# A change to a kernel

A Trainium2 kernel in raw Bass. Each change is traced through the code before it is run; then its result is given, and at the end why.

## The inputs

From the reference program:

~~~python
kernel_name = 'mk_conv_seq_d1_conv_nchw1024_6e6e71'
_drawn_inputs = setup_inputs
def setup_inputs(seed: int = 0):
    np.random.seed(seed)
    _w = jnp.asarray
    def _rec_inputs():
        import jax
        import jax.numpy as jnp
        _gk = jax.random.key(seed)
        x = -0.000125 + 0.9999 * jax.random.normal(jax.random.fold_in(_gk, 1), (32, 1024, 32, 32), jnp.float32)
        return x
    x = _rec_inputs()
    def _L0_conv_setup():
        import jax, jax.numpy as jnp
        import numpy as np
        HPLANES = 256
        def _maxpool2(x):
            B, C, H, W = x.shape
            return x.reshape(B, C, H // 2, 2, W // 2, 2).max(axis=(3, 5))
        key = jax.random.key(seed)
        ks = jax.random.split(key, 5)
        B, C, H, W = (32, 1024, 32, 32)
        hp = HPLANES
        std = 0.01
        return {'x': jax.random.normal(ks[0], (B, C, H, W), jnp.float32), 'theta_w': jax.random.normal(ks[1], (hp, C), jnp.float32) * std, 'theta_b': jnp.zeros((hp,), jnp.float32), 'phi_w': jax.random.normal(ks[2], (hp, C), jnp.float32) * std, 'phi_b': jnp.zeros((hp,), jnp.float32), 'g_w': jax.random.normal(ks[3], (hp, C), jnp.float32) * std, 'g_b': jnp.zeros((hp,), jnp.float32), 'z_w': jax.random.normal(ks[4], (C, hp), jnp.float32) * std, 'z_b': jnp.zeros((C,), jnp.float32)}
    _L0_conv_all = _L0_conv_setup()
    _L0_conv_in = {k: v for k, v in _L0_conv_all.items() if k in ('theta_w', 'theta_b', 'phi_w', 'phi_b', 'g_w', 'g_b', 'z_w', 'z_b', )}
    del _L0_conv_all
    return {
        "x": x,
        "L0_conv_theta_w": _L0_conv_in["theta_w"],
        "L0_conv_theta_b": _L0_conv_in["theta_b"],
        "L0_conv_phi_w": _L0_conv_in["phi_w"],
        "L0_conv_phi_b": _L0_conv_in["phi_b"],
        "L0_conv_g_w": _L0_conv_in["g_w"],
        "L0_conv_g_b": _L0_conv_in["g_b"],
        "L0_conv_z_w": _L0_conv_in["z_w"],
        "L0_conv_z_b": _L0_conv_in["z_b"],
    }
def setup_inputs(seed=0):
    import zlib
    import numpy as np
    out = dict(_drawn_inputs(seed))
    spreads = {'L0_conv_theta_b': (0.0, 0.8),
     'L0_conv_phi_b': (0.0, 0.8),
     'L0_conv_g_b': (0.0, 0.467),
     'L0_conv_z_b': (0.0, 0.1)}
    factors = {'L0_conv_theta_w': 8.0, 'L0_conv_phi_w': 8.0}
    for name, (base, spread) in spreads.items():
        noise = np.random.default_rng([zlib.crc32(name.encode()), seed]).standard_normal(out[name].shape)
        drawn = base * np.exp(spread * noise) if base else spread * noise
        out[name] = jnp.asarray(drawn.astype(out[name].dtype))
    for name, factor in factors.items():
        out[name] = (out[name] * factor).astype(out[name].dtype)
    return out
~~~

## The kernel

This version passes the check below.

~~~python
import concourse.bass as bass
from concourse import mybir
from contextlib import ExitStack
P = 128
Q = 32
IMAGES = 32
C = 1024
D = 256
SIDE = 32
N = SIDE * SIDE
M = N // 4
KT = C // P
DT = D // P
MT = M // P
H = N // 2
MH = M // 2
NT = H // P
HALVES = 2 * IMAGES
PERIOD = 2
FIRST = 2
TAIL = 4
TURNS = (HALVES - FIRST - TAIL) // PERIOD
CH = 4
KC = KT // CH
XB = 4
XS = 4
SCALE = float(D) ** -0.5
PIECES = 4
WP = KT * D // PIECES
THETA, PHI, G = range(3)
TH_B, PH_B, G_B, Z_B = 0, DT, 2 * DT, 3 * DT
NB = 3 * DT + KT
HI, LO = 0, 1
PRODUCTS = ((HI, HI), (HI, LO), (LO, HI))
HB = H // 2
TB = KT // 2
A11, A12, S4, A22N, S1, S2, S3 = range(7)
B11, B21, T3, B22, T1, T2, T4 = range(7)
B12 = T3
SPLITS = ((B11, T3), (T1, T4 + 1), (T3, T1))
P1, P2, P6, P5, P7, P3, P4 = range(7)
A_TOP, U_TOP, C11, V_BOT, C22, C12, C21 = range(7)
SUMS = 14
def non_local_block(nc, x, theta_wt, phi_wt, g_wt, z_wt, biases, out):
    f32 = mybir.dt.float32
    f32r = mybir.dt.float32r
    ALU = mybir.AluOpType
    ACT = mybir.ActivationFunctionType
    AX = mybir.AxisListType
    x_v = x.rearrange("b (k p) (j n) -> b j p k n", p=P, j=2)
    out_v = out.rearrange("b (k p) (j n) -> b j p k n", p=P, j=2)
    weights_dram = [w.rearrange("(c k p) d -> c p k d", c=PIECES, p=P) for w in (theta_wt, phi_wt, g_wt)]
    z_dram = z_wt.rearrange("(t p) (c n) -> c t p n", p=P, n=WP)
    with ExitStack() as ctx:
        def sb(name, shape, dt):
            return ctx.enter_context(nc.sbuf_tensor(name, shape, dt))
        def sem(name):
            return ctx.enter_context(nc.semaphore(name))
        theta = [sb(f"theta_{s}", [P, KT, D], f32r) for s in ("hi", "lo")]
        phi = [sb(f"phi_{s}", [P, KT, D], f32r) for s in ("hi", "lo")]
        gw = [sb(f"g_{s}", [P, KT, D], f32r) for s in ("hi", "lo")]
        weights = [theta, phi, gw]
        zw = [sb(f"z_{s}", [P, 7, TB * P], f32r) for s in ("hi", "lo")]
        bias = sb("bias", [P, NB], f32)
        phi_bias = sb("phi_bias", [P, DT], f32)
        xb = [sb(f"x{i}", [P, KC, H], f32) for i in range(XB)]
        xs = [[sb(f"x_split_{s}{i}", [P, KC, H], f32r) for s in ("hi", "lo")] for i in range(XS)]
        x_top = [sb(f"x_top{i}", [P, TB, H], f32) for i in range(2)]
        x_bot = sb("x_bot", [P, TB, H], f32)
        pooled = sb("pooled", [P, KT, MH], f32)
        xp = [sb(f"xp_{s}", [P, KT, M], f32r) for s in ("hi", "lo")]
        q = [sb(f"q_{s}", [P, DT, H], f32r) for s in ("hi", "lo")]
        k = [sb(f"k_{s}", [P, DT, M], f32r) for s in ("hi", "lo")]
        vt = [sb(f"vt_{s}", [P, MT, D], f32r) for s in ("hi", "lo")]
        probs = sb("probs", [P, NT, M], f32)
        negmax = sb("negmax", [P, NT], f32)
        rowsum = sb("rowsum", [P, NT], f32)
        rowinv = sb("rowinv", [P, NT], f32)
        pt_raw = sb("pt_raw", [P, MT, H], f32)
        pt = [sb(f"pt_{s}", [P, MT, H], f32r) for s in ("hi", "lo")]
        att_f = sb("att_f", [P, 8, HB], f32)
        att = [sb(f"att_{s}", [P, 7, HB], f32r) for s in ("hi", "lo")]
        bank = [ctx.enter_context(nc.psum_tensor(f"bank{i}", [P, 512], f32)) for i in range(8)]
        q_bank = bank[0:2]
        s_bank = bank[2:4]
        a_bank = bank[4:6]
        k_bank, v_bank = bank[2], bank[6]
        o_y, o_v, o_x = bank[2:4], bank[4:6], bank[6:8]
        w_loaded = [[sem(f"w_loaded{i}{p}") for p in range(PIECES)] for i in range(len(weights))]
        z_loaded = [sem(f"z_loaded{p}") for p in range(PIECES)]
        bias_loaded = sem("bias_loaded")
        x_loaded = [sem(f"x_loaded{i}") for i in range(XB)]
        top_loaded = [[sem(f"top_loaded{i}{j}") for j in range(2)] for i in range(2)]
        bot_loaded = [sem(f"bot_loaded{j}") for j in range(2)]
        top_stored = [sem(f"top_stored{i}") for i in range(2)]
        bot_stored = [sem(f"bot_stored{j}") for j in range(2)]
        top_ready = sem("top_ready")
        bot_ready = sem("bot_ready")
        w_hi = sem("w_hi")
        w_ready = sem("w_ready")
        z_sum = sem("z_sum")
        z_hi = sem("z_hi")
        z_ready = sem("z_ready")
        phi_bias_ready = sem("phi_bias_ready")
        x_hi = sem("x_hi")
        x_ready = sem("x_ready")
        x_used = sem("x_used")
        pooled_done = sem("pooled_done")
        xp_hi = sem("xp_hi")
        xp_ready = sem("xp_ready")
        q_done = sem("q_done")
        q_hi = sem("q_hi")
        q_ready = sem("q_ready")
        k_done = sem("k_done")
        k_hi = sem("k_hi")
        k_ready = sem("k_ready")
        v_done = sem("v_done")
        v_hi = sem("v_hi")
        v_ready = sem("v_ready")
        s_done = sem("s_done")
        max_ready = sem("max_ready")
        exp_done = sem("exp_done")
        inv_done = sem("inv_done")
        p_ready = sem("p_ready")
        pt_raw_done = sem("pt_raw_done")
        pt_hi = sem("pt_hi")
        pt_ready = sem("pt_ready")
        a_done = sem("a_done")
        att_copied = sem("att_copied")
        t_done = sem("t_done")
        att_hi = sem("att_hi")
        att_ready = sem("att_ready")
        o_done = sem("o_done")
        o_added = sem("o_added")
        def raw(t):
            return t.bitcast(f32)
        def flat(t):
            return t[:, :, :].rearrange("p a b -> p (a b)")
        def piece(i, p, part):
            return flat(weights[i][part])[:, p * WP:(p + 1) * WP]
        def staged(i, p):
            return (x_top[0], x_bot, x_top[1])[i][:, p, :]
        def z_sums(i):
            return flat(att_f)[:, i * WP:(i + 1) * WP]
        def steps(eng, step):
            step(0, 0)
            step(0, 1)
            with eng.Fori(0, TURNS) as turn:
                for s in range(FIRST, FIRST + PERIOD):
                    step(turn, s)
            for s in range(FIRST, FIRST + TAIL):
                step(TURNS, s)
        def exists(turn, s, ahead):
            return not isinstance(turn, int) or PERIOD * turn + s + ahead < HALVES
        def begun(turn, s, least):
            return not isinstance(turn, int) or PERIOD * turn + s >= least
        def upto(turn, s, each, more):
            return turn * (PERIOD * each) + (s * each + more)
        def image_of(turn, s, more=0):
            return turn * (PERIOD // 2) + (s // 2 + more)
        def chunk_loads(turn, s, c):
            return turn * (PERIOD * CH // XB * 16) + 16 * ((CH * s + c) // XB + 1)
        def x_chunk(s, c):
            return xb[(CH * s + c) % XB]
        def x_split(s, c):
            return xs[(CH * s + c) % XS]
        block = ctx.enter_context(nc.Block())
        @block.sync
        def _(sp):
            def load_x(turn, s, c):
                if begun(turn, s, 1):
                    if isinstance(turn, int):
                        sp.wait_ge(pooled_done, upto(turn, s, CH, c + 1 - XB))
                    sp.wait_ge(x_ready, upto(turn, s, CH, c + 1 - XB))
                sp.dma_start(x_chunk(s, c)[:, :, :], x_v[image_of(turn, s), s % 2, :, c * KC:(c + 1) * KC, :]).then_inc(
                    x_loaded[(CH * s + c) % XB], 16)
            def load_weights(i, p):
                sp.dma_start(staged(i, p).rearrange("p (k d) -> p k d", d=D), weights_dram[i][p]).then_inc(w_loaded[i][p], 16)
            def load_top(turn, s):
                if begun(turn, s, 2):
                    sp.wait_ge(top_stored[s % 2], turn * (PERIOD // 2 * 32) + 32 * (s // 2))
                else:
                    sp.wait_ge(w_ready, ((THETA, G)[s] + 1) * PIECES)
                for j in (1, 0):
                    sp.dma_start(x_top[s % 2][:, 2 * j:2 * j + 2, :], x_v[image_of(turn, s), s % 2, :, 2 * j:2 * j + 2, :]).then_inc(
                        top_loaded[s % 2][j], 16)
            def load_bot(turn, s):
                for j in range(2):
                    if begun(turn, s, 1):
                        sp.wait_ge(bot_stored[j], upto(turn, s, 16, 0))
                    else:
                        sp.wait_ge(z_ready, 7)
                    sp.dma_start(x_bot[:, 2 * j:2 * j + 2, :], x_v[image_of(turn, s), s % 2, :, TB + 2 * j:TB + 2 * j + 2, :]).then_inc(
                        bot_loaded[j], 16)
            def store_top(turn, s):
                for j in range(2):
                    sp.wait_ge(o_added, upto(turn, s, SUMS, 2 * C12 + j + 1))
                    sp.dma_start(out_v[image_of(turn, s), s % 2, :, 2 * j:2 * j + 2, :], x_top[s % 2][:, 2 * j:2 * j + 2, :]).then_inc(
                        top_stored[s % 2], 16)
            def store_bot(turn, s):
                for j in range(2):
                    sp.wait_ge(o_added, upto(turn, s, SUMS, 2 * C21 + j + 1))
                    sp.dma_start(out_v[image_of(turn, s), s % 2, :, TB + 2 * j:TB + 2 * j + 2, :], x_bot[:, 2 * j:2 * j + 2, :]).then_inc(
                        bot_stored[j], 16)
            for c in range(CH):
                load_weights(THETA, c)
                load_x(0, 0, c)
            for p in range(PIECES):
                load_weights(PHI, p)
            for c in range(CH):
                load_x(0, 1, c)
            for p in range(PIECES):
                load_weights(G, p)
            sp.wait_ge(w_ready, (PHI + 1) * PIECES)
            for p in range(PIECES):
                sp.dma_start(x_bot[:, p, :], z_dram[p // 2, p % 2]).then_inc(z_loaded[p], 16)
            for c in range(CH):
                load_x(0, 2, c)
            def step(turn, s):
                load_top(turn, s)
                if begun(turn, s, 1):
                    load_bot(turn, s - 1)
                if exists(turn, s, 3):
                    for c in range(CH - 1):
                        load_x(turn, s + 3, c)
                if begun(turn, s, 1):
                    store_top(turn, s - 1)
                if exists(turn, s, 3):
                    load_x(turn, s + 3, CH - 1)
                if begun(turn, s, 1):
                    store_bot(turn, s - 1)
            steps(sp, step)
            last = FIRST + TAIL - 1
            load_bot(TURNS, last)
            store_top(TURNS, last)
            store_bot(TURNS, last)
            for j in range(2):
                sp.wait_ge(top_stored[j], IMAGES * 32)
                sp.wait_ge(bot_stored[j], HALVES * 16)
        @block.scalar
        def _(act):
            act.dma_start(bias[:, :], biases).then_inc(bias_loaded, 16)
            def hi_weights(i, p):
                act.wait_ge(w_loaded[i][p], 16)
                nc.scalar.activation(piece(i, p, HI), staged(i, p), ACT.Copy,
                                     scale=SCALE if i == PHI else 1.0).then_inc(w_hi, 1)
            def hi_x(turn, s, c):
                act.wait_ge(x_loaded[(CH * s + c) % XB], chunk_loads(turn, s, c))
                if begun(turn, s, 1) or c >= XS:
                    act.wait_ge(x_used, upto(turn, s, CH, c + 1 - XS))
                nc.scalar.activation(flat(x_split(s, c)[HI]), flat(x_chunk(s, c)), ACT.Copy).then_inc(x_hi, 1)
            def hi_pooled(turn, s, source):
                act.wait_ge(pooled_done, upto(turn, s, CH, CH))
                nc.scalar.activation(xp[HI][:, :, (s % 2) * MH:(s % 2 + 1) * MH], source, ACT.Copy).then_inc(xp_hi, 1)
            def hi_q(turn, s):
                for m in range(DT):
                    if m < DT - 1:
                        act.wait_ge(q_done, upto(turn, s, DT - 1, m + 1))
                    else:
                        act.wait_ge(x_used, upto(turn, s, CH, CH))
                    nc.scalar.activation(q[HI][:, m, :], q_bank[m][:, :], ACT.Identity,
                                         bias=bias[:, TH_B + m:TH_B + m + 1]).then_inc(q_hi, 1)
            def hi_k(image):
                act.wait_ge(k_done, image + 1)
                for m in range(DT):
                    nc.scalar.activation(k[HI][:, m, :], k_bank[:, m * M:(m + 1) * M], ACT.Identity,
                                         bias=phi_bias[:, m:m + 1]).then_inc(k_hi, 1)
            def hi_v(image):
                act.wait_ge(v_done, image + 1)
                nc.scalar.activation(flat(vt[HI]), v_bank[:, :], ACT.Copy).then_inc(v_hi, 1)
            def copy_att(turn, s):
                for m in range(DT):
                    act.wait_ge(a_done, upto(turn, s, DT, m + 1))
                    nc.scalar.activation(att_f[:, m:m + 3:2, :], a_bank[m][:, :].rearrange("p (j n) -> p j n", n=HB), ACT.Identity,
                                         bias=bias[:, G_B + m:G_B + m + 1]).then_inc(att_copied, 1)
            def hi_att(turn, s, group):
                if group:
                    act.wait_ge(t_done, upto(turn, s, 4, 2 + group))
                else:
                    act.wait_ge(att_copied, upto(turn, s, DT, DT))
                a, b = SPLITS[group]
                nc.scalar.activation(att[HI][:, a:b, :], att_f[:, a:b, :], ACT.Copy).then_inc(att_hi, 1)
            def add_bias(tile, i):
                return nc.scalar.activation(tile, tile, ACT.Identity, bias=bias[:, Z_B + i:Z_B + i + 1])
            def bias_top(turn, s):
                for j in range(2):
                    act.wait_ge(top_loaded[s % 2][j], turn * (PERIOD // 2 * 16) + 16 * (s // 2 + 1))
                    for i in (2 * j, 2 * j + 1):
                        last = add_bias(x_top[s % 2][:, i, :], i)
                    last.then_inc(top_ready, 1)
            def bias_bot(turn, s):
                for j in range(2):
                    act.wait_ge(bot_loaded[j], upto(turn, s, 16, 16))
                    for i in (2 * j, 2 * j + 1):
                        last = add_bias(x_bot[:, i, :], TB + i)
                    last.then_inc(bot_ready, 1)
            def hi_z(i, source, scale=1.0):
                nc.scalar.activation(zw[HI][:, i, :], source, ACT.Copy, scale=scale).then_inc(z_hi, 1)
            for c in range(CH):
                hi_weights(THETA, c)
                hi_x(0, 0, c)
            hi_pooled(0, 0, pooled[:, :, :])
            for p in range(PIECES):
                hi_weights(PHI, p)
            hi_x(0, 1, 0)
            hi_x(0, 1, 1)
            act.wait_ge(bias_loaded, 16)
            hi_q(0, 0)
            hi_x(0, 1, 2)
            hi_x(0, 1, 3)
            hi_pooled(0, 1, pt_raw[:, :, :].rearrange("p a (b n) -> p (a b) n", n=MH))
            for p in range(PIECES):
                hi_weights(G, p)
            act.wait_ge(phi_bias_ready, 1)
            hi_k(0)
            def exps(turn, s):
                for i in range(NT):
                    if i % 2 == 0:
                        act.wait_ge(max_ready, upto(turn, s, 2, i // 2 + 1))
                    nc.scalar.activation(probs[:, i, :], s_bank[i // 2][:, (i % 2) * M:(i % 2 + 1) * M], ACT.Exp,
                                         bias=negmax[:, i:i + 1], accum_out=rowsum[:, i:i + 1]).then_inc(exp_done, 1)
            def normalize(turn, s):
                act.wait_ge(inv_done, upto(turn, s, 1, 1))
                for i in range(NT):
                    nc.scalar.activation(probs[:, i, :], probs[:, i, :], ACT.Copy, scale=rowinv[:, i:i + 1]).then_inc(p_ready, 1)
            def hi_pt(turn, s):
                act.wait_ge(pt_raw_done, upto(turn, s, P // Q, P // Q))
                nc.scalar.activation(flat(pt[HI]), flat(pt_raw), ACT.Copy).then_inc(pt_hi, 1)
            def split_z():
                for i, p in ((A11, 0), (A12, 1), (A22N, 3)):
                    act.wait_ge(z_loaded[p], 16)
                    hi_z(i, x_bot[:, p, :], -1.0 if i == A22N else 1.0)
                for n, i in enumerate((S1, S3, S2, S4)):
                    act.wait_ge(z_sum, n + 1)
                    hi_z(i, z_sums(n))
            def step_even(turn, s):
                more, next_x = exists(turn, s, 1), exists(turn, s, 2)
                behind = begun(turn, s, 1)
                exps(turn, s)
                normalize(turn, s)
                hi_v(image_of(turn, s))
                if behind:
                    hi_att(turn, s - 1, 1)
                    hi_att(turn, s - 1, 2)
                if next_x:
                    hi_x(turn, s + 2, 0)
                if behind:
                    bias_bot(turn, s - 1)
                if next_x:
                    hi_x(turn, s + 2, 1)
                bias_top(turn, s)
                hi_pt(turn, s)
                if not behind:
                    split_z()
                if next_x:
                    hi_x(turn, s + 2, 2)
                if more:
                    hi_q(turn, s + 1)
                if next_x:
                    hi_x(turn, s + 2, 3)
                    hi_pooled(turn, s + 2, pooled[:, :, :])
                if not behind:
                    act.wait_ge(z_ready, 7)
                copy_att(turn, s)
                hi_att(turn, s, 0)
            def step_odd(turn, s):
                more, next_x = exists(turn, s, 1), exists(turn, s, 2)
                exps(turn, s)
                hi_att(turn, s - 1, 1)
                normalize(turn, s)
                hi_att(turn, s - 1, 2)
                if next_x:
                    hi_x(turn, s + 2, 0)
                if next_x:
                    hi_x(turn, s + 2, 1)
                bias_bot(turn, s - 1)
                if next_x:
                    hi_pooled(turn, s + 2, pooled[:, :, :])
                    hi_x(turn, s + 2, 2)
                bias_top(turn, s)
                if more:
                    hi_q(turn, s + 1)
                if next_x:
                    hi_x(turn, s + 2, 3)
                hi_pt(turn, s)
                if more:
                    hi_k(image_of(turn, s, 1))
                copy_att(turn, s)
                hi_att(turn, s, 0)
            def step(turn, s):
                (step_even, step_odd)[s % 2](turn, s)
            steps(act, step)
            last = FIRST + TAIL - 1
            hi_att(TURNS, last, 1)
            hi_att(TURNS, last, 2)
            bias_bot(TURNS, last)
        @block.gpsimd
        def _(pool):
            def lo_x(turn, s, c):
                pool.wait_ge(x_hi, upto(turn, s, CH, c + 1))
                if begun(turn, s, 2):
                    pool.wait_ge(pooled_done, upto(turn, s, CH, c + 1))
                hi, lo = x_split(s, c)
                nc.gpsimd.tensor_tensor(flat(lo), flat(x_chunk(s, c)), raw(flat(hi)), ALU.subtract).then_inc(x_ready, 1)
            def lo_pooled(turn, s):
                ms = slice((s % 2) * MH, (s % 2 + 1) * MH)
                pool.wait_ge(xp_hi, upto(turn, s, 1, 1))
                nc.gpsimd.tensor_tensor(xp[LO][:, :, ms], pooled[:, :, :], raw(xp[HI][:, :, ms]),
                                        ALU.subtract).then_inc(xp_ready, 1)
            def lo_pt(turn, s):
                pool.wait_ge(pt_hi, upto(turn, s, 1, 1))
                nc.gpsimd.tensor_tensor(flat(pt[LO]), flat(pt_raw), raw(flat(pt[HI])), ALU.subtract).then_inc(pt_ready, 1)
            def difference(t, a, b):
                nc.gpsimd.tensor_tensor(att_f[:, t, :], att_f[:, a, :], att_f[:, b, :], ALU.subtract).then_inc(t_done, 1)
            def lo_att(turn, s, group):
                a, b = SPLITS[group]
                pool.wait_ge(att_hi, upto(turn, s, 3, group + 1))
                nc.gpsimd.tensor_tensor(att[LO][:, a:b, :], att_f[:, a:b, :], raw(att[HI][:, a:b, :]),
                                        ALU.subtract).then_inc(att_ready, 1)
            def blocks(turn, s):
                pool.wait_ge(att_copied, upto(turn, s, DT, DT))
                difference(T1, B12, B11)
                pool.wait_ge(t_done, upto(turn, s, 4, 1))
                difference(T2, B22, T1)
                lo_att(turn, s, 0)
                pool.wait_ge(t_done, upto(turn, s, 4, 2))
                difference(T4, T2, B21)
                difference(T3, B22, B12)
            for c in range(CH):
                lo_x(0, 0, c)
            lo_pooled(0, 0)
            for c in range(CH):
                lo_x(0, 1, c)
            def step(turn, s):
                next_x = exists(turn, s, 2)
                if begun(turn, s, 1):
                    lo_att(turn, s - 1, 1)
                    lo_att(turn, s - 1, 2)
                if next_x:
                    lo_x(turn, s + 2, 0)
                    lo_x(turn, s + 2, 1)
                    if s % 2:
                        lo_pooled(turn, s + 2)
                        lo_x(turn, s + 2, 2)
                        lo_x(turn, s + 2, 3)
                lo_pt(turn, s)
                if next_x and s % 2 == 0:
                    lo_x(turn, s + 2, 2)
                    lo_x(turn, s + 2, 3)
                    lo_pooled(turn, s + 2)
                blocks(turn, s)
            steps(pool, step)
            last = FIRST + TAIL - 1
            lo_att(TURNS, last, 1)
            lo_att(TURNS, last, 2)
        @block.vector
        def _(dve):
            def lo_weights(i, p):
                dve.wait_ge(w_hi, i * PIECES + p + 1)
                nc.vector.scalar_tensor_tensor(out=piece(i, p, LO), in0=staged(i, p),
                                               scalar=SCALE if i == PHI else 1.0, in1=raw(piece(i, p, HI)),
                                               op0=ALU.mult, op1=ALU.subtract).then_inc(w_ready, 1)
            def max_pool(turn, s, c, target):
                dve.wait_ge(x_loaded[(CH * s + c) % XB], chunk_loads(turn, s, c))
                squares = x_chunk(s, c)[:, :, :].rearrange("p k (r two w tow) -> p (k r) w two tow", two=2, tow=2, w=SIDE // 2)
                nc.vector.tensor_reduce(flat(target)[:, c * KC * MH:(c + 1) * KC * MH].rearrange("p (r w) -> p r w", w=SIDE // 2),
                                        squares, AX.XY, ALU.max).then_inc(pooled_done, 1)
            def lo_q(turn, s):
                for m in range(DT):
                    dve.wait_ge(q_hi, upto(turn, s, DT, m + 1))
                    nc.vector.scalar_tensor_tensor(out=q[LO][:, m, :], in0=q_bank[m][:, :],
                                                   scalar=bias[:, TH_B + m:TH_B + m + 1], in1=raw(q[HI][:, m, :]),
                                                   op0=ALU.add, op1=ALU.subtract).then_inc(q_ready, 1)
            def lo_k(image):
                dve.wait_ge(k_hi, image * DT + DT)
                for m in range(DT):
                    nc.vector.scalar_tensor_tensor(out=k[LO][:, m, :], in0=k_bank[:, m * M:(m + 1) * M],
                                                   scalar=phi_bias[:, m:m + 1], in1=raw(k[HI][:, m, :]),
                                                   op0=ALU.add, op1=ALU.subtract).then_inc(k_ready, 1)
            def lo_v(image):
                dve.wait_ge(v_hi, image + 1)
                nc.vector.tensor_tensor(flat(vt[LO]), v_bank[:, :], raw(flat(vt[HI])), ALU.subtract).then_inc(v_ready, 1)
            def transpose_probs(turn, s, b):
                if b == 0:
                    dve.wait_ge(p_ready, upto(turn, s, NT, NT))
                for a in range(P // Q):
                    src = probs[a * Q:(a + 1) * Q, :, :].rearrange("p i (t b m) -> p i t b m", t=MT, m=Q)[:, :, :, b, :]
                    dst = pt_raw[b * Q:(b + 1) * Q, :, :].rearrange("p t (i a n) -> p i t a n", i=NT, n=Q)[:, :, :, a, :]
                    last = nc.vector.transpose(dst, src)
                last.then_inc(pt_raw_done, 1)
            def add(turn, s, which):
                group, source, rows, cols = ((P1, o_x, 0, 0), (P6, o_x, 0, 1), (P2, o_y, 0, 0), (P5, o_v, 1, 1),
                                             (P7, o_x, 1, 1), (P3, o_v, 0, 1), (P4, o_x, 1, 0))[which]
                for j in range(2):
                    dve.wait_ge(o_done, upto(turn, s, SUMS, 2 * group + j + 1))
                    if which == A_TOP:
                        dve.wait_ge(top_ready, upto(turn, s, 2, j + 1))
                    elif which == C11:
                        dve.wait_ge(o_added, upto(turn, s, SUMS, 2 * A_TOP + j + 1))
                    elif which == V_BOT:
                        dve.wait_ge(bot_ready, upto(turn, s, 2, j + 1))
                    elif which == C22:
                        dve.wait_ge(o_added, upto(turn, s, SUMS, 2 * V_BOT + j + 1))
                    tiles = (x_bot if rows else x_top[s % 2])[:, 2 * j:2 * j + 2, cols * HB:(cols + 1) * HB]
                    nc.vector.tensor_tensor(tiles, source[j][:, :].rearrange("p (i n) -> p i n", n=HB), tiles,
                                            ALU.add).then_inc(o_added, 1)
            def sum_z():
                def z_block(p):
                    return x_bot[:, p, :]
                for p in range(PIECES):
                    dve.wait_ge(z_loaded[p], 16)
                nc.vector.tensor_tensor(z_sums(0), z_block(2), z_block(3), ALU.add).then_inc(z_sum, 1)
                nc.vector.tensor_tensor(z_sums(1), z_block(0), z_block(2), ALU.subtract).then_inc(z_sum, 1)
                dve.wait_ge(z_sum, 1)
                nc.vector.tensor_tensor(z_sums(2), z_sums(0), z_block(0), ALU.subtract).then_inc(z_sum, 1)
                dve.wait_ge(z_sum, 3)
                nc.vector.tensor_tensor(z_sums(3), z_block(1), z_sums(2), ALU.subtract).then_inc(z_sum, 1)
            def lo_z():
                sources = ((A11, x_bot[:, 0, :]), (A12, x_bot[:, 1, :]), (A22N, x_bot[:, 3, :]),
                           (S1, z_sums(0)), (S3, z_sums(1)), (S2, z_sums(2)), (S4, z_sums(3)))
                for n, (i, source) in enumerate(sources):
                    dve.wait_ge(z_hi, n + 1)
                    nc.vector.scalar_tensor_tensor(out=zw[LO][:, i, :], in0=source, scalar=-1.0 if i == A22N else 1.0,
                                                   in1=raw(zw[HI][:, i, :]), op0=ALU.mult, op1=ALU.subtract).then_inc(z_ready, 1)
            for c in range(CH):
                lo_weights(THETA, c)
                max_pool(0, 0, c, pooled)
            for c in range(CH):
                max_pool(0, 1, c, pt_raw)
            for p in range(PIECES):
                lo_weights(PHI, p)
            dve.wait_ge(xp_hi, 2)
            nc.vector.tensor_tensor(xp[LO][:, :, MH:], pt_raw[:, :, :].rearrange("p a (b n) -> p (a b) n", n=MH),
                                    raw(xp[HI][:, :, MH:]), ALU.subtract).then_inc(xp_ready, 1)
            dve.wait_ge(bias_loaded, 16)
            nc.vector.tensor_scalar(phi_bias[:, :], bias[:, PH_B:PH_B + DT], SCALE, None,
                                    ALU.mult).then_inc(phi_bias_ready, 1)
            lo_q(0, 0)
            for p in range(PIECES):
                lo_weights(G, p)
            dve.wait_ge(phi_bias_ready, 1)
            lo_k(0)
            def max_scores(turn, s):
                for b in range(2):
                    dve.wait_ge(s_done, upto(turn, s, 2, b + 1))
                    nc.vector.tensor_reduce(negmax[:, 2 * b:2 * b + 2], s_bank[b][:, :].rearrange("p (i m) -> p i m", m=M),
                                            AX.X, ALU.max, negate=True).then_inc(max_ready, 1)
            def invert(turn, s):
                dve.wait_ge(exp_done, upto(turn, s, NT, NT))
                nc.vector.reciprocal(rowinv[:, :], rowsum[:, :]).then_inc(inv_done, 1)
            def pool_ahead(turn, s, c):
                if exists(turn, s, 2):
                    if c == 0:
                        dve.wait_ge(xp_ready, upto(turn, s, 1, 2))
                    max_pool(turn, s + 2, c, pooled)
            def step_first(turn, s):
                max_scores(turn, s)
                pool_ahead(turn, s, 0)
                invert(turn, s)
                pool_ahead(turn, s, 1)
                lo_v(image_of(turn, s))
                for b in range(P // Q):
                    transpose_probs(turn, s, b)
                sum_z()
                pool_ahead(turn, s, 2)
                pool_ahead(turn, s, 3)
                lo_z()
                lo_q(turn, s + 1)
            def step_even(turn, s):
                max_scores(turn, s)
                pool_ahead(turn, s, 0)
                invert(turn, s)
                pool_ahead(turn, s, 1)
                lo_v(image_of(turn, s))
                transpose_probs(turn, s, 0)
                transpose_probs(turn, s, 1)
                add(turn, s - 1, A_TOP)
                transpose_probs(turn, s, 2)
                transpose_probs(turn, s, 3)
                add(turn, s - 1, U_TOP)
                add(turn, s - 1, C11)
                pool_ahead(turn, s, 2)
                add(turn, s - 1, V_BOT)
                add(turn, s - 1, C22)
                pool_ahead(turn, s, 3)
                add(turn, s - 1, C12)
                lo_q(turn, s + 1)
                add(turn, s - 1, C21)
            def step_odd(turn, s):
                max_scores(turn, s)
                pool_ahead(turn, s, 0)
                invert(turn, s)
                pool_ahead(turn, s, 1)
                add(turn, s - 1, A_TOP)
                transpose_probs(turn, s, 0)
                pool_ahead(turn, s, 2)
                pool_ahead(turn, s, 3)
                add(turn, s - 1, U_TOP)
                transpose_probs(turn, s, 1)
                add(turn, s - 1, C11)
                add(turn, s - 1, V_BOT)
                transpose_probs(turn, s, 2)
                add(turn, s - 1, C22)
                transpose_probs(turn, s, 3)
                add(turn, s - 1, C12)
                if exists(turn, s, 1):
                    lo_q(turn, s + 1)
                add(turn, s - 1, C21)
                if exists(turn, s, 1):
                    lo_k(image_of(turn, s, 1))
            def step(turn, s):
                if not begun(turn, s, 1):
                    step_first(turn, s)
                else:
                    (step_even, step_odd)[s % 2](turn, s)
            steps(dve, step)
            last = FIRST + TAIL - 1
            for which in range(7):
                add(TURNS, last, which)
        @block.tensor
        def _(pe):
            def product(dst, stationary, moving, start, stop, reopens=False):
                for n, (a, b) in enumerate(PRODUCTS):
                    last = nc.tensor.matmul(dst, stationary(a), moving(b), start=start and n == 0,
                                            stop=stop and n == len(PRODUCTS) - 1, skip_group_check=reopens)
                return last
            def project_q(turn, s, c):
                if not exists(turn, s, 0):
                    return
                pe.wait_ge(x_ready, upto(turn, s, CH, c + 1))
                for m in range(DT):
                    for i in range(KC):
                        kt = c * KC + i
                        last = product(q_bank[m][:, :], lambda a: theta[a][:, kt, m * P:(m + 1) * P],
                                       lambda b: x_split(s, c)[b][:, i, :], kt == 0, kt == KT - 1)
                    if c == CH - 1 and m < DT - 1:
                        last.then_inc(q_done, 1)
                last.then_inc(x_used, 1)
            def project_k():
                for m in range(DT):
                    for kt in range(KT):
                        last = product(k_bank[:, m * M:(m + 1) * M], lambda a: phi[a][:, kt, m * P:(m + 1) * P],
                                       lambda b: xp[b][:, kt, :], kt == 0, kt == KT - 1)
                last.then_inc(k_done, 1)
            def project_v():
                for m in range(MT):
                    for kt in range(KT):
                        last = product(v_bank[:, m * D:(m + 1) * D], lambda a: xp[a][:, kt, m * P:(m + 1) * P],
                                       lambda b: gw[b][:, kt, :], kt == 0, kt == KT - 1)
                last.then_inc(v_done, 1)
            def scores(turn, s):
                pe.wait_ge(k_ready, image_of(turn, s, 1) * DT)
                pe.wait_ge(q_ready, upto(turn, s, DT, DT))
                for i in range(NT):
                    for m in range(DT):
                        last = product(s_bank[i // 2][:, (i % 2) * M:(i % 2 + 1) * M],
                                       lambda a: q[a][:, m, i * P:(i + 1) * P], lambda b: k[b][:, m, :],
                                       m == 0, m == DT - 1)
                    if i % 2:
                        last.then_inc(s_done, 1)
            def attend(turn, s):
                pe.wait_ge(v_ready, image_of(turn, s, 1))
                pe.wait_ge(pt_ready, upto(turn, s, 1, 1))
                for m in range(DT):
                    if begun(turn, s, 1):
                        pe.wait_ge(o_added, upto(turn, s - 1, SUMS, 2 * C12 + m + 1))
                    for mt in range(MT):
                        last = product(a_bank[m][:, :], lambda a: vt[a][:, mt, m * P:(m + 1) * P],
                                       lambda b: pt[b][:, mt, :], mt == 0, mt == MT - 1)
                    last.then_inc(a_done, 1)
            def project_out(turn, s, group):
                if not begun(turn, s, 0):
                    return
                zi, bi, banks, opens = ((A11, B11, o_x, True), (A12, B21, o_y, True), (S2, T2, o_x, False),
                                        (S1, T1, o_v, True), (S3, T3, o_x, False), (S4, B22, o_v, False),
                                        (A22N, T4, o_x, False))[group]
                reads = (None, None, A_TOP, None, U_TOP, V_BOT, C22)[group]
                if group == P1:
                    pe.wait_ge(att_ready, upto(turn, s, 3, 1))
                elif group == P6:
                    pe.wait_ge(att_ready, upto(turn, s, 3, 2))
                elif group == P7:
                    pe.wait_ge(att_ready, upto(turn, s, 3, 3))
                for j in range(2):
                    if reads is not None:
                        pe.wait_ge(o_added, upto(turn, s, SUMS, 2 * reads + j + 1))
                    for i in (2 * j, 2 * j + 1):
                        last = product(banks[j][:, (i % 2) * HB:(i % 2 + 1) * HB], lambda a: zw[a][:, zi, i * P:(i + 1) * P],
                                       lambda b: att[b][:, bi, :], opens and i % 2 == 0, True, True)
                    last.then_inc(o_done, 1)
            for c in range(CH):
                pe.wait_ge(w_ready, THETA * PIECES + c + 1)
                project_q(0, 0, c)
            pe.wait_ge(w_ready, (PHI + 1) * PIECES)
            pe.wait_ge(xp_ready, 2)
            project_k()
            pe.wait_ge(w_ready, (G + 1) * PIECES)
            project_v()
            def step(turn, s):
                scores(turn, s)
                if begun(turn, s, 2):
                    pe.wait_ge(o_added, upto(turn, s - 1, SUMS, 0))
                if s % 2 == 0 and begun(turn, s, 1):
                    project_v()
                project_q(turn, s + 1, 0)
                if s % 2 == 0:
                    pe.wait_ge(v_ready, image_of(turn, s, 1))
                elif not begun(turn, s, 2):
                    pe.wait_ge(z_ready, 7)
                project_out(turn, s - 1, P1)
                project_q(turn, s + 1, 1)
                pe.wait_ge(exp_done, upto(turn, s, NT, NT))
                project_out(turn, s - 1, P2)
                project_out(turn, s - 1, P6)
                project_q(turn, s + 1, 2)
                project_out(turn, s - 1, P5)
                project_out(turn, s - 1, P7)
                project_q(turn, s + 1, 3)
                project_out(turn, s - 1, P3)
                project_out(turn, s - 1, P4)
                if s % 2 and exists(turn, s, 1):
                    pe.wait_ge(xp_ready, upto(turn, s, 1, 3))
                    pe.wait_ge(o_added, upto(turn, s - 1, SUMS, 2 * C11 + 1))
                    project_k()
                attend(turn, s)
            steps(pe, step)
            last = FIRST + TAIL - 1
            pe.wait_ge(o_added, upto(TURNS, last, SUMS, 0))
            for group in range(7):
                project_out(TURNS, last, group)
def kernel(x, L0_conv_theta_w, L0_conv_theta_b, L0_conv_phi_w, L0_conv_phi_b, L0_conv_g_w, L0_conv_g_b,
           L0_conv_z_w, L0_conv_z_b):
    import numpy as np
    import concourse.bacc as bacc
    from concourse.bass_utils import run_bass_kernel_spmd
    def columns(b):
        return np.asarray(b).reshape(-1, P).T
    x = np.asarray(x)
    arrays = {
        "x": np.ascontiguousarray(x.reshape(IMAGES, C, N)),
        "theta_wt": np.ascontiguousarray(np.asarray(L0_conv_theta_w).T),
        "phi_wt": np.ascontiguousarray(np.asarray(L0_conv_phi_w).T),
        "g_wt": np.ascontiguousarray(np.asarray(L0_conv_g_w).T),
        "z_wt": np.ascontiguousarray(np.asarray(L0_conv_z_w).T),
        "biases": np.ascontiguousarray(np.concatenate(
            [columns(L0_conv_theta_b), columns(L0_conv_phi_b), columns(L0_conv_g_b), columns(L0_conv_z_b)], axis=1)),
    }
    nc = bacc.Bacc("TRN2", target_bir_lowering=False, num_devices=1, dynamic_dma_scratch_size=1024)
    f32 = mybir.dt.float32
    args = [nc.dram_tensor(name, a.shape, f32, kind="ExternalInput").ap() for name, a in arrays.items()]
    out = nc.dram_tensor("out", (IMAGES, C, N), f32, kind="ExternalOutput").ap()
    non_local_block(nc, *args, out)
    result = run_bass_kernel_spmd(nc, [arrays], core_ids=[0])
    return result.results[0]["out"].reshape(x.shape)
~~~

## The check

Each version is built for the chip and then run in the instruction-level simulator with its race detector on. The run must end, and the outputs must be finite and agree with the reference within bounds. A version can fail by a data race, a semaphore race, a deadlock, NaN or inf, wrong values, a read of memory that it has not written, or a refusal by the build. The simulator fills memory that was never written with NaN and refuses most reads of bytes that still belong to an earlier tile.

## Change 1, to the kernel above

~~~diff
--- before.py
+++ after.py
@@ -156,6 +156,16 @@
             return not isinstance(turn, int) or PERIOD * turn + s >= least
         def upto(turn, s, each, more):
             return turn * (PERIOD * each) + (s * each + more)
+        def is_last(turn, s, more=0):
+            return isinstance(turn, int) and PERIOD * turn + s == HALVES - 1 - more
+        def products_done(turn, s, group, j):
+            if is_last(turn, s, 2):
+                group = {P7: P3, P3: P7}.get(group, group)
+            return upto(turn, s, SUMS, 2 * group + j + 1)
+        def sums_added(turn, s, which, j):
+            if is_last(turn, s, 2):
+                which = {C22: C12, C12: C22}.get(which, which)
+            return upto(turn, s, SUMS, 2 * which + j + 1)
         def image_of(turn, s, more=0):
             return turn * (PERIOD // 2) + (s // 2 + more)
         def chunk_loads(turn, s, c):
@@ -194,12 +204,12 @@
                         bot_loaded[j], 16)
             def store_top(turn, s):
                 for j in range(2):
-                    sp.wait_ge(o_added, upto(turn, s, SUMS, 2 * C12 + j + 1))
+                    sp.wait_ge(o_added, sums_added(turn, s, C12, j))
                     sp.dma_start(out_v[image_of(turn, s), s % 2, :, 2 * j:2 * j + 2, :], x_top[s % 2][:, 2 * j:2 * j + 2, :]).then_inc(
                         top_stored[s % 2], 16)
             def store_bot(turn, s):
                 for j in range(2):
-                    sp.wait_ge(o_added, upto(turn, s, SUMS, 2 * C21 + j + 1))
+                    sp.wait_ge(o_added, sums_added(turn, s, C21, j))
                     sp.dma_start(out_v[image_of(turn, s), s % 2, :, TB + 2 * j:TB + 2 * j + 2, :], x_bot[:, 2 * j:2 * j + 2, :]).then_inc(
                         bot_stored[j], 16)
             for c in range(CH):
@@ -363,6 +373,28 @@
                     act.wait_ge(z_ready, 7)
                 copy_att(turn, s)
                 hi_att(turn, s, 0)
+            def step_last_but_one(turn, s):
+                exps(turn, s)
+                normalize(turn, s)
+                hi_v(image_of(turn, s))
+                hi_att(turn, s - 1, 1)
+                hi_att(turn, s - 1, 2)
+                bias_bot(turn, s - 1)
+                bias_top(turn, s)
+                hi_pt(turn, s)
+                hi_q(turn, s + 1)
+                exps(turn, s + 1)
+                copy_att(turn, s)
+            def step_last(turn, s):
+                normalize(turn, s)
+                hi_att(turn, s - 1, 0)
+                hi_att(turn, s - 1, 1)
+                hi_att(turn, s - 1, 2)
+                bias_bot(turn, s - 1)
+                bias_top(turn, s)
+                hi_pt(turn, s)
+                copy_att(turn, s)
+                hi_att(turn, s, 0)
             def step_odd(turn, s):
                 more, next_x = exists(turn, s, 1), exists(turn, s, 2)
                 exps(turn, s)
@@ -388,6 +420,10 @@
                 copy_att(turn, s)
                 hi_att(turn, s, 0)
             def step(turn, s):
+                if is_last(turn, s, 1):
+                    return step_last_but_one(turn, s)
+                if is_last(turn, s):
+                    return step_last(turn, s)
                 (step_even, step_odd)[s % 2](turn, s)
             steps(act, step)
             last = FIRST + TAIL - 1
@@ -483,6 +519,8 @@
             def transpose_probs(turn, s, b):
                 if b == 0:
                     dve.wait_ge(p_ready, upto(turn, s, NT, NT))
+                    if is_last(turn, s):
+                        dve.wait_ge(pt_ready, upto(turn, s, 1, 0))
                 for a in range(P // Q):
                     src = probs[a * Q:(a + 1) * Q, :, :].rearrange("p i (t b m) -> p i t b m", t=MT, m=Q)[:, :, :, b, :]
                     dst = pt_raw[b * Q:(b + 1) * Q, :, :].rearrange("p t (i a n) -> p i t a n", i=NT, n=Q)[:, :, :, a, :]
@@ -492,15 +530,15 @@
                 group, source, rows, cols = ((P1, o_x, 0, 0), (P6, o_x, 0, 1), (P2, o_y, 0, 0), (P5, o_v, 1, 1),
                                              (P7, o_x, 1, 1), (P3, o_v, 0, 1), (P4, o_x, 1, 0))[which]
                 for j in range(2):
-                    dve.wait_ge(o_done, upto(turn, s, SUMS, 2 * group + j + 1))
+                    dve.wait_ge(o_done, products_done(turn, s, group, j))
                     if which == A_TOP:
                         dve.wait_ge(top_ready, upto(turn, s, 2, j + 1))
                     elif which == C11:
-                        dve.wait_ge(o_added, upto(turn, s, SUMS, 2 * A_TOP + j + 1))
+                        dve.wait_ge(o_added, sums_added(turn, s, A_TOP, j))
                     elif which == V_BOT:
                         dve.wait_ge(bot_ready, upto(turn, s, 2, j + 1))
                     elif which == C22:
-                        dve.wait_ge(o_added, upto(turn, s, SUMS, 2 * V_BOT + j + 1))
+                        dve.wait_ge(o_added, sums_added(turn, s, V_BOT, j))
                     tiles = (x_bot if rows else x_top[s % 2])[:, 2 * j:2 * j + 2, cols * HB:(cols + 1) * HB]
                     nc.vector.tensor_tensor(tiles, source[j][:, :].rearrange("p (i n) -> p i n", n=HB), tiles,
                                             ALU.add).then_inc(o_added, 1)
@@ -586,6 +624,36 @@
                 add(turn, s - 1, C12)
                 lo_q(turn, s + 1)
                 add(turn, s - 1, C21)
+            def step_last_but_one(turn, s):
+                max_scores(turn, s)
+                invert(turn, s)
+                lo_v(image_of(turn, s))
+                transpose_probs(turn, s, 0)
+                transpose_probs(turn, s, 1)
+                add(turn, s - 1, A_TOP)
+                transpose_probs(turn, s, 2)
+                transpose_probs(turn, s, 3)
+                add(turn, s - 1, U_TOP)
+                add(turn, s - 1, C11)
+                add(turn, s - 1, V_BOT)
+                lo_q(turn, s + 1)
+                add(turn, s - 1, C12)
+                max_scores(turn, s + 1)
+            def step_last(turn, s):
+                invert(turn, s)
+                add(turn, s - 2, C22)
+                add(turn, s - 2, C21)
+                transpose_probs(turn, s, 0)
+                add(turn, s - 1, A_TOP)
+                transpose_probs(turn, s, 1)
+                add(turn, s - 1, U_TOP)
+                transpose_probs(turn, s, 2)
+                add(turn, s - 1, C11)
+                add(turn, s - 1, V_BOT)
+                transpose_probs(turn, s, 3)
+                add(turn, s - 1, C22)
+                add(turn, s - 1, C12)
+                add(turn, s - 1, C21)
             def step_odd(turn, s):
                 max_scores(turn, s)
                 pool_ahead(turn, s, 0)
@@ -609,6 +677,10 @@
                 if exists(turn, s, 1):
                     lo_k(image_of(turn, s, 1))
             def step(turn, s):
+                if is_last(turn, s, 1):
+                    return step_last_but_one(turn, s)
+                if is_last(turn, s):
+                    return step_last(turn, s)
                 if not begun(turn, s, 1):
                     step_first(turn, s)
                 else:
@@ -663,7 +735,7 @@
                 pe.wait_ge(pt_ready, upto(turn, s, 1, 1))
                 for m in range(DT):
                     if begun(turn, s, 1):
-                        pe.wait_ge(o_added, upto(turn, s - 1, SUMS, 2 * C12 + m + 1))
+                        pe.wait_ge(o_added, sums_added(turn, s - 1, C12, m))
                     for mt in range(MT):
                         last = product(a_bank[m][:, :], lambda a: vt[a][:, mt, m * P:(m + 1) * P],
                                        lambda b: pt[b][:, mt, :], mt == 0, mt == MT - 1)
@@ -679,11 +751,11 @@
                     pe.wait_ge(att_ready, upto(turn, s, 3, 1))
                 elif group == P6:
                     pe.wait_ge(att_ready, upto(turn, s, 3, 2))
-                elif group == P7:
+                elif group == P7 or group == P3 and is_last(turn, s, 2):
                     pe.wait_ge(att_ready, upto(turn, s, 3, 3))
                 for j in range(2):
                     if reads is not None:
-                        pe.wait_ge(o_added, upto(turn, s, SUMS, 2 * reads + j + 1))
+                        pe.wait_ge(o_added, sums_added(turn, s, reads, j))
                     for i in (2 * j, 2 * j + 1):
                         last = product(banks[j][:, (i % 2) * HB:(i % 2 + 1) * HB], lambda a: zw[a][:, zi, i * P:(i + 1) * P],
                                        lambda b: att[b][:, bi, :], opens and i % 2 == 0, True, True)
@@ -696,7 +768,37 @@
             project_k()
             pe.wait_ge(w_ready, (G + 1) * PIECES)
             project_v()
+            def step_last_but_one(turn, s):
+                scores(turn, s)
+                pe.wait_ge(o_added, upto(turn, s - 1, SUMS, 0))
+                project_v()
+                project_q(turn, s + 1, 0)
+                pe.wait_ge(v_ready, image_of(turn, s, 1))
+                project_out(turn, s - 1, P1)
+                project_q(turn, s + 1, 1)
+                pe.wait_ge(exp_done, upto(turn, s, NT, NT))
+                project_out(turn, s - 1, P2)
+                project_out(turn, s - 1, P6)
+                project_q(turn, s + 1, 2)
+                project_out(turn, s - 1, P5)
+                project_q(turn, s + 1, 3)
+                project_out(turn, s - 1, P3)
+                pe.wait_ge(o_added, sums_added(turn, s - 1, C11, 1))
+                scores(turn, s + 1)
+                attend(turn, s)
+                project_out(turn, s - 1, P7)
+                project_out(turn, s - 1, P4)
+            def step_last(turn, s):
+                pe.wait_ge(o_added, upto(turn, s - 1, SUMS, 0))
+                pe.wait_ge(exp_done, upto(turn, s, NT, NT))
+                for group in range(7):
+                    project_out(turn, s - 1, group)
+                attend(turn, s)
             def step(turn, s):
+                if is_last(turn, s, 1):
+                    return step_last_but_one(turn, s)
+                if is_last(turn, s):
+                    return step_last(turn, s)
                 scores(turn, s)
                 if begun(turn, s, 2):
                     pe.wait_ge(o_added, upto(turn, s - 1, SUMS, 0))
~~~

### Trace

1. Hunks in diff order.
- Helpers `is_last`, `products_done`, `sums_added`: for one half they swap the indices P7/P3 and C22/C12 in `o_done` and `o_added` counts.
- SP `store_top`/`store_bot`: waits go through `sums_added`.
- ACT `step_last_but_one`/`step_last` and dispatch: the order of `exps`, `copy_att`, `hi_att`, `bias_*` (`probs`, `rowsum`, `att_f`, `att[HI]`, `x_top`, `x_bot`).
- DVE `transpose_probs`: an extra `pt_ready` wait (`pt_raw`). `add`: the new counts.
- DVE last two steps and dispatch: `negmax`, `rowinv`, C12 before C22.
- PE `attend` and `project_out`: new counts, and P3 also waits on `att_ready`.
- PE last two steps and dispatch: `scores(63)` and `attend(62)` now precede P7 and P4 of half 61 (banks 2 to 7, `att`, `vt`, `pt`).

2. Which halves are hit? HALVES = 64 and TURNS = 29. The loop covers halves 2 to 59, and the tail is turn 29 with s = 2..5, halves 60..63. `is_last(29,5)` is 63 == 63, `is_last(29,4,1)` is 62 == 62, and `is_last(29,3,2)` is 61 == 61. A symbolic turn gives False, so the loop is unchanged. Halves 62 and 63 get the new steps, and the swap applies to half 61.

3. Do the swapped counts match the issue order? PE on half 61 issues P1, P2, P6, P5, P3, P7, P4. P3 is therefore fifth, count 61·14+8+j+1, and `products_done` maps P3 to 4 and P7 to 5. DVE adds A_TOP, U_TOP, C11, V_BOT, C12, then C22 and C21 through `add(turn, s - 2, ...)`. C12 maps to 4 and C22 to 5. A_TOP, C11 and C21 are unmapped and keep their places. Both agree.

4. Does P3 read ready operands in its earlier place? P3 uses B22 = 3, written by split group 2 (slots 2 and 3). `elif group == P7 or group == P3 and is_last(turn, s, 2)` waits for `att_ready` 61·3+3. It accumulates in banks 4 and 5 after V_BOT has read them. Closed.

5. Can `scores(63)` overwrite banks 2 and 3 too soon? P2(61) wrote them and C11 reads them; `sums_added(turn, s - 1, C11, 1)` gives 61·14+6, the end of C11. The `exp_done` wait for half 62 precedes P2(61), so the exps of half 62 have left those banks. P2(62) later waits for `exp_done` of half 63. Closed. Bank 6 and 7 sums stay open under P7 and P4; no matmul in between opens those banks.

6. Are the softmax buffers safe? `exps(63)` writes `probs` after `hi_pt(62)`, which waits for all four `pt_raw_done` of half 62, so the transposes have read `probs`. `rowsum` was read by `invert(62)`, awaited by `normalize(62)`. `negmax` is rewritten after `invert(62)` awaited all the exps of half 62. `pt_raw` is rewritten after the new wait for `pt_ready` of half 62, which follows `pt_hi`. Closed.

7. Is there a cycle? PE: P3(61) needs V_BOT; DVE reaches V_BOT without needing anything beyond P5 and `bias_bot(61)`. Then `lo_q(63)` needs `hi_q(63)`, which comes after `hi_pt(62)`, whose transposes precede U_TOP. `scores(63)` then runs, and `max_scores(63)`, `exps(63)` and `invert(63)` follow. `attend(62)` needs C12(61), which DVE does before `max_scores(63)`. P7 needs U_TOP; C22 needs P7; P4 needs C22; C21 needs P4. SP stores the bottom of half 61 after C21, then loads for `bias_bot(62)` and `bias_top(63)`. ACT reaches those after its `hi_att` calls, which depend only on Pool. No cycle.

8. Banks 4 and 5 for `attend(62)`: the wait for C12(61), 61·14+8+m+1, covers the last reader. P5(62) opens them again only after P1(62) waited for `att_ready`, which follows `att_copied`. Closed.

9. `att_f` for half 62: `copy_att(62)` waits for `a_done`. PE had passed P3(61), which waited for all three `att_ready` of half 61, so Pool has finished reading the old `att_f`. Closed.

10. `att` itself: in the unchanged steps all seven groups of half s-1 precede `attend(s)`. The `a_done` wait in `copy_att` therefore also protects `att` against the next split. Now PE issues
`attend(turn, s)`
`project_out(turn, s - 1, P7)`
`project_out(turn, s - 1, P4)`.
P7 reads slot T3 = 2 and P4 reads slot T4 = 6, both in HI and LO. What keeps the split of half 62 off them?
ACT after `copy_att(62)`: `normalize(63)` waits for `inv_done`, raised by `invert(63)`. On DVE that comes before `add(turn, s - 2, C22)`, so it says nothing about P7 or P4. `hi_att(62,0)` writes slots 0 and 1, whose readers P1 and P2 precede `attend(62)`; that one is safe.
`hi_att(62,1)` writes `att[HI][:, 4:7, :]` after `t_done` 62·4+3.

11. Does `t_done` carry an order from P4? Pool's `blocks(62)` waits for `att_copied`, its own `t_done`, and `att_hi` of group 0. `att_copied` goes back to `a_done(62)`, attached to the attend matmuls before P7 and P4. No PE completion after `attend(62)` enters. So `hi_att(62,1)` writes HI slot 6 with nothing ordering it after P4(61)'s reads. P4 is moreover held back by C22(61), which DVE runs after `invert(63)`.
Pool's `lo_att(62,1)` waits only for `att_hi`, and writes LO slots 4 to 6 likewise. Group 2 (slots 2 and 3) is similarly unordered with P7(61): its count is `t_done` 62·4+4. The Trainium skill's overview says the engines run in parallel and are ordered only through semaphores, so issue order on PE does not hold ACT or Pool back.

12. Could another route supply the order? P4(61) raises `o_done`, DVE adds C21(61), SP stores it and loads the bottom for half 62, and `bias_bot(62)` waits for that load. In `step_last` on ACT, `bias_bot` stands after `hi_att(turn, s - 1, 1)` and `hi_att(turn, s - 1, 2)`, too late. PE's own wait for `o_added` of half 61 guards only PE. The hazard stays open.

13. Remaining: `pt[HI]` for half 63 is written after `copy_att(62)`, so after `attend(62)` read it. `x_top[1]` is reloaded after its store of half 61, which waits for C12, the last top addition. No new operand type, memory or space is involved.

14. The counts, PSUM banks and progress hold. The fault forecast is a write-after-read race on `att`: ACT and Pool refill slots 4 to 6 and 2 to 3 for half 62 while P4 and P7 of half 61 may still read them. Timing may usually let those matmuls finish first, since Pool's work delays `t_done`; that would keep the values right but supply no order for the race detector. The missing order exists on every schedule.

Verdict before the run: it fails with a data race (chance of passing: 8 in 100).

### Result

The version failed with a data race.

~~~text
RaceCondition: Single-core race (core 0)
WRITE(att_hi) without proper synchronization with prior op READ(att_hi) which is PE instruction #13644, but this WRITE is only synchronized with PE instructions through #13620.
Prior Instruction I-3831 :  PE Matmult out=[dt.float32@bank7_set+256:[[512, 128], [1, 256]]] in=[dt.float32r@att_hi_set+1536:[[1792, 128], [1, 256]], dt.float32r@z_lo_set+1920:[[3584, 128], [1, 128]]] start_tensor_calc=False stop_tensor_calc=True tile_size=(128, 128) tile_position=(0, 0)  update:S[o_done]++1
Current Instruction I-926 : ACT Activation wait:S[t_done]>=251 out=[dt.float32r@att_hi_set+1024:[[1792, 128], [1, 768]]] in=[dt.float32@att_f_set+1024:[[2048, 128], [1, 768]], 0, 1, 0] func=ActivationFunctionType.Copy  update:S[att_hi]++1
~~~

## Trying a fix

Steps 10 and 11 found it: I-926, with t_done>=251 (62·4+3), writes att_hi slots 4 to 6; I-3831 reads slot 6 (offset 1536) for P4(61). The new P4-after-attend order exposes it. ACT needs o_done through P4(61), covering P7 and Pool's lo_att too.

~~~diff
--- before.py
+++ after.py
@@ -389,4 +389,5 @@
                 normalize(turn, s)
                 hi_att(turn, s - 1, 0)
+                act.wait_ge(o_done, upto(turn, s - 2, SUMS, SUMS))
                 hi_att(turn, s - 1, 1)
                 hi_att(turn, s - 1, 2)
~~~

The wait asks for 62·14 = 868, the last increment of P4(61), and P7 comes earlier on PE. Both later HI splits follow it, and Pool's LO splits follow through att_hi. Progress holds: P4(61) needs C22(61), which needs P7(61) and invert(63), whose exps ACT has already issued; none needs the held splits. PE alone raises o_done, in order. The remaining risk is another hazard in the reordered last halves that this race hid. Chance of passing: 88 in 100.

The patched version passed the check.

The pass confirms in the simulator that the added order closes the reported race and that the last steps still finish; the patched version was not run on a chip. It cures the fault: one wait covers P7 and P4 and, through `att_hi`, Pool's LO writes. It gives up the overlap of ACT's last two `att` splits of half 62 with P7 and P4 of half 61. The change's order on PE stays.

## Why change 1 failed

The deciding rule, from the Trainium skill's overview, is that engines run in parallel unless a semaphore orders them. Before the change, all seven groups of the previous half preceded `attend` on PE, so `a_done`, passed on through `att_copied` and `t_done`, also covered their reads of `att`. A chip could multiply half 61 by overwritten blocks, depending on timing; not run.

The trace in hindsight. The forecast was right. Steps 10 and 11 decided it, and they hold: from PE, the refill's waits carry order no further than `a_done` of half 62. The P7 pair on slot 2 and Pool's LO writes, named in step 11, are not in the message; by the code they were just as unordered, and the patched version orders them. Its pass bears out the counts of step 3 in the simulator, and step 7's finding of no cycle also with the added wait.

To carry over. When reads of a buffer are moved behind the instruction whose semaphore releases its refill, the old wait no longer covers them. Look for another order from the moved reads to the refill on each engine that writes the buffer, and add a wait where there is none.
